# A change to a kernel

A Trainium2 kernel in raw Bass. Each change is traced through the code before it is run; then its result is given, and at the end why.

## The inputs

The reference program's inputs, by name, type and shape:

~~~text
x: float32 [16, 256, 256]
ctx_512: float32 [16, 256, 128]
L0_attn_Wq: float32 [256, 256]
L0_attn_Wk: float32 [256, 256]
L0_attn_Wv: float32 [256, 256]
L0_attn_lambda_params: float32 [4]
L0_attn_g1: float32 [256]
L0_attn_g2: float32 [16]
L0_attn_g3: float32 [256]
L0_attn_W1: float32 [256, 256]
L0_attn_W2: float32 [256, 256]
L0_xattn_Wq: float32 [256, 256]
L0_xattn_bq: float32 [256]
L0_xattn_Wk: float32 [128, 256]
L0_xattn_bk: float32 [256]
L0_xattn_Wv: float32 [128, 256]
L0_xattn_bv: float32 [256]
L0_ffn_wi: float32 [1024, 256]
L0_ffn_bi: float32 [1024]
L0_ffn_wo: float32 [256, 1024]
L0_ffn_bo: float32 [256]
L0_ffn_lora_A: float32 [8, 16, 256]
L0_ffn_lora_B: float32 [8, 1024, 16]
L0_ffn_gate_w: float32 [8, 256]
L0_ffn_gate_b: float32 [8]
~~~

## The kernel

This version passes the check below. Parts that the changes do not touch are left out, as marked.

~~~python
from contextlib import ExitStack
import numpy as np
import concourse.bass as bass
from concourse import mybir
F32 = mybir.dt.float32
F32R = mybir.dt.float32r
BF16 = mybir.dt.bfloat16
ALU = mybir.AluOpType
ACT = mybir.ActivationFunctionType
AX_X = mybir.AxisListType.X
P = 128
UNITS = 16
T = 256
TT = T // P
D = 256
KD = D // P
H, HD = 16, 16
GT = P // H
GROUPS = T // GT
# ... lines 20 to 27 left out
SLOT_FULL = 16 * (UNITS // 2)
class Unit:
    def __init__(self, pair, offset, least):
        self.pair, self.offset = pair, offset
        self.index = 2 * pair + offset
        self.slot = offset % 2
        self.turn = pair + offset // 2
        self.least = least
    def has(self, back):
        return self.least >= back
    def before(self, back):
        return Unit(self.pair, self.offset - back, self.least - back)
def nth(u, per_unit, k, loops=0):
    return u.index * per_unit + (k + loops * UNITS * per_unit)
def landed(u, dmas=1, loops=0):
    return u.turn * (16 * dmas) + 16 * dmas + loops * SLOT_FULL * dmas
def over_units(eng, units, stages):
    last = max(lag for lag, _ in stages)
    deepest = 4 if last <= 2 else 6
    assert last + 2 <= deepest and units % 2 == 0
    def step(t, pair=None):
        for lag, emit in stages:
            if pair is not None:
                emit(Unit(pair, t - lag, deepest - lag))
            elif 0 <= t - lag < units:
                emit(Unit(0, t - lag, t - lag))
    for t in range(deepest):
        step(t)
    with eng.Fori(deepest // 2, units // 2) as pair:
        for t in range(2):
            step(t, pair)
    for t in range(units, units + last):
        step(t)
def decoder(nc, x, ctx_512, Wq, Wk, Wv, lam, g1, g2, g3, W1, W2,
            xWq, xbq, xWk, xbk, xWv, xbv, wi, bi, wo, bo, lora_A, lora_B, gate_w, gate_b, out):
    assert x.shape == (UNITS, T, D)
    with ExitStack() as ctx:
        names = set()
        def sb(name, shape, dt=F32, where=ctx):
            return where.enter_context(nc.sbuf_tensor(name, shape, dt))
        def sem(name):
            assert name not in names
            names.add(name)
            return ctx.enter_context(nc.semaphore(name))
        bank = [ctx.enter_context(nc.psum_tensor(f"bank{i}", [P, 512], F32)) for i in range(8)]
# ... lines 73 to 82 left out
        lbT = pair("lbT", [P, FF])
        gwT = pair("gwT", [P, KD, P])
        identf = sb("identf", [P, P])
        identb = sb("identb", [P, P], BF16)
        g1c = sb("g1c", [P, KD])
# ... lines 88 to 94 stand in the diff
        bqbk = sb("bqbk", [P, 1])
        bqk = sb("bqk", [P, 1])
        qfac = sb("qfac", [P, 1])
        slotmask = sb("slotmask", [P, GT])
        tril = sb("tril", [P, EX, EX])
        mhalf = sb("mhalf", [P, GROUPS])
        qkv_d = nc.dram_tensor("qkv_scratch", (3, UNITS, T, D), F32).ap()
        w_d = nc.dram_tensor("attn_scratch", (UNITS, T, D), F32).ap()
        x1_d = nc.dram_tensor("x1_scratch", (UNITS, T, D), F32).ap()
        x2_d = nc.dram_tensor("x2_scratch", (UNITS, T, D), F32).ap()
# ... lines 105 to 107 left out
        with ExitStack() as a:
            n_in = sb("n_in", [P, 2, D], F32, a)
            nat = {"q": n_in}
            for key in ("k", "v", "w1", "w2", "xq"):
                nat[key] = sb("n_" + key, [P, 2, D], F32, a)
# ... lines 113 to 124 left out
            g2raw = sb("g2raw", [P, H, HD], F32, a)
# ... lines 126 to 131 left out
        s_w = {k: sem("w_" + k) for k in ("early", "late", "small")}
# ... lines 133 to 151 left out
        with ExitStack() as a:
            xin = sb("xin", [P, 2, TT, D], F32, a)
            a_st = sb("a_st", [P, 2, TT, 6], F32, a)
            a_mv = sb("a_mv", [P, 2, TT, 2], F32, a)
            a_ve = sb("a_ve", [P, 2, TT], F32, a)
            a_rs = sb("a_rs", [P, 2, TT], F32, a)
            a_xn = sb("a_xn", [P, 2, TT, D], F32, a)
            a_xT = [pair(f"a_xT{i}", [P, KD, T], a) for i in range(2)]
            a_neg = sb("a_neg", [P, 2, 512], F32, a)
            a_exp = sb("a_exp", [P, 2, 512], F32, a)
            a_elu = sb("a_elu", [P, 2, 512], F32, a)
            a_out = sb("a_out", [P, 2, TT, 3 * D], F32, a)
        a_qk, a_v, a_negd, a_expd = sem("a_qk"), sem("a_v"), sem("a_negd"), sem("a_expd")
        a_elud, a_fin, a_vcopy = sem("a_elud"), sem("a_fin"), sem("a_vcopy")
        with ExitStack() as a:
            h_k = sb("h_k", [P, 2, 512], F32, a)
            h_v = sb("h_v", [P, 2, 512], F32, a)
            h_q = sb("h_q", [P, 2, 512], F32, a)
# ... lines 170 to 185 stand in the diff
            m_x = sb("m_x", [P, 2, TT, D], F32, a)
            m_sq = sb("m_sq", [P, TT, D], F32, a)
            m_ss = sb("m_ss", [P, TT * H], F32, a)
            m_ms = sb("m_ms", [P, TT * H], F32, a)
            m_rh = sb("m_rh", [P, TT * H], F32, a)
# ... lines 191 to 235 left out
        c_cturned, c_chi, c_clo = sem("c_cturned"), sem("c_chi"), sem("c_clo")
        c_cnhi, c_cnlo = sem("c_cnhi"), sem("c_cnlo")
        c_u, c_uhi, c_ulo = sem("c_u"), sem("c_uhi"), sem("c_ulo")
        c_s, c_mxd, c_mrd, c_nbd, c_pd, c_invd = sem("c_s"), sem("c_mxd"), sem("c_mrd"), sem("c_nbd"), sem("c_pd"), sem("c_invd")
        c_pturned, c_phi, c_plo = sem("c_pturned"), sem("c_phi"), sem("c_plo")
# ... lines 241 to 246 stand in the diff
            f_ve = sb("f_ve", [P, 2, TT], F32, a)
            f_rs = sb("f_rs", [P, 2, TT], F32, a)
            f_xn = sb("f_xn", [P, 2, TT, D], F32, a)
            f_xT = [pair(f"f_xT{i}", [P, KD, T], a) for i in range(2)]
            f_lT = sb("f_lT", [P, T], F32, a)
# ... lines 252 to 271 left out
            f_h1 = sb("f_h1", [P, 2, 512], F32, a)
            f_h2 = sb("f_h2", [P, 2, 512], F32, a)
            f_hs = sb("f_hs", [P, 2, 512], F32, a)
            f_hT = [pair(f"f_hT{i}", [P, FT, T], a) for i in range(2)]
            f_y = sb("f_y", [P, 2, TT, D], F32, a)
# ... lines 277 to 283 stand in the diff
        def blocks(key, rows, k):
            return [nat[key][:, m, k * P:(k + 1) * P] for m in rows]
        jobs = []
        for k in range(KD):
            jobs.append((blocks("q", (0, 1), k) + blocks("k", (0, 1), k), wqkvT, (k, 0, 512), k))
        for k in range(KD):
            jobs.append((blocks("v", (0, 1), k), wqkvT, (k, 512, 768), k))
        for key, dst in (("w1", w1T), ("w2", w2T)):
            jobs.append((blocks(key, (0, 1), 0) + blocks(key, (0, 1), 1), dst, None, None))
# ... lines 293 to 296 left out
        for j in range(0, FT, 2):
            jobs.append((blocks("wo", (0, 1), j) + blocks("wo", (0, 1), j + 1), woT, ("rows", j), None))
# ... lines 299 to 303 left out
        def target(part, at):
            if at is None:
                return part[:, :, :].rearrange("p a b -> p (a b)")
            if at[0] == "rows":
                return part[:, at[1]:at[1] + 2, :].rearrange("p a b -> p (a b)")
# ... lines 309 to 321 stand in the diff
            loads = [(nat["q"][:, m, :], Wq.rearrange("(h e) f -> e h f", e=HD)[8 * m:8 * m + 8]) for m in range(2)]
            loads += [(nat[k], w.rearrange("(m p) f -> p m f", p=P)) for k, w in
                      (("k", Wk), ("v", Wv), ("w1", W1), ("w2", W2), ("xq", xWq), ("xk", xWk), ("xv", xWv))]
            for dst, src in loads:
                sp.dma_start(dst if len(dst.shape) < 3 else dst[:, :, :], src).then_inc(s_w["early"], 16)
            small = [(g1c[:, :], g1.rearrange("(k p) -> p k", p=P)),
# ... lines 328 to 334 stand in the diff
                     (bqc[:, :], xbq.rearrange("(k p) -> p k", p=P)),
                     (bkc[:, :], xbk.rearrange("(k p) -> p k", p=P))]
            for dst, src in small:
                sp.dma_start(dst, src, allow_slow_non_contiguous=True).then_inc(s_w["small"], 16)
            sp.wait_ge(s_gclear, 1)
# ... lines 340 to 344 left out
            for dst, src in late:
                sp.dma_start(dst, src).then_inc(s_w["late"], 16)
            assert (len(loads), len(small), len(late)) == (N_EARLY, N_SMALL, N_LATE)
            sp.wait_ge(s_foldlo, 3)
            sp.wait_ge(s_wlo, len(jobs))
            def load_x(u):
                if u.has(2):
                    sp.wait_ge(ln_norm, nth(u, 1, -1, 0))
                apart(sp)
                sp.dma_start(xin[:, u.slot], x_t[u.index]).then_inc(ln_in[u.slot], 16)
            def store_qkv(u):
                sp.wait_ge(a_fin, nth(u, 2 * 3, 6))
                sp.wait_ge(a_vcopy, nth(u, 1, 1))
                for s in range(3):
                    sp.dma_start(tiles(qkv_d[s])[u.index],
                                 a_out[:, u.slot, :, s * D:(s + 1) * D]).then_inc(a_stored[u.slot], 16)
            over_units(sp, UNITS, [(0, load_x), (2, store_qkv)])
            for i in range(2):
                sp.wait_ge(a_stored[i], 3 * SLOT_FULL)
            def regroup(u, s):
                return qkv_d[s, u.index].rearrange("(g t) (h e) -> t h g e", t=GT, e=HD)
            def load_kv(u):
                if u.has(2):
                    sp.wait_ge(h_part["k"][3], nth(u, 1, -1))
                    sp.wait_ge(h_part["v"][3], nth(u, 1, -1))
                apart(sp)
                for dst, s, landing in ((h_k, 1, h_kin), (h_v, 2, h_vin)):
                    sp.dma_start(dst[:, u.slot].rearrange("p (g e) -> p g e", e=HD), regroup(u, s)).then_inc(landing[u.slot], 16)
            def load_q(u):
                if u.has(2):
                    sp.wait_ge(h_part["q"][3], nth(u, 1, -1))
                apart(sp)
                sp.dma_start(h_q[:, u.slot].rearrange("p (g e) -> p g e", e=HD), regroup(u, 0)).then_inc(h_qin[u.slot], 16)
            def store_w(u):
                sp.wait_ge(h_wd, nth(u, 1, 1))
# ... lines 380 to 386 stand in the diff
                if u.has(2):
                    sp.wait_ge(m_n1d, nth(u, 1, -1))
                    sp.wait_ge(m_xad, nth(u, 1, -1))
                apart(sp)
                sp.dma_start(m_w[:, u.slot], tiles(w_d)[u.index]).then_inc(m_in[u.slot], 16)
                sp.dma_start(m_x[:, u.slot], x_t[u.index]).then_inc(m_in[u.slot], 16)
            def store_x1(u):
                sp.wait_ge(m_yd, nth(u, 1, 1))
                apart(sp)
                sp.dma_start(x1_t[u.index], m_y[:, u.slot]).then_inc(stored[u.slot], 16)
            over_units(sp, UNITS, [(0, load_w), (2, store_x1)])
            for i in range(2):
                sp.wait_ge(stored[i], 2 * SLOT_FULL)
            def load_xc(u):
                if u.has(2):
                    sp.wait_ge(c_xbd, nth(u, 1, -1))
                    apart(sp)
                    sp.wait_ge(ln_norm, nth(u, 1, -1, 1))
                    apart(sp)
                    sp.wait_ge(c_cnlo, nth(u, 1, -1))
                    apart(sp)
                    sp.wait_ge(c_cturned, nth(u, 1, -1))
                apart(sp)
                sp.dma_start(c_x[:, u.slot], x1_t[u.index]).then_inc(ln_in[u.slot], 16)
                sp.dma_start(c_c[:, u.slot], ctx_t[u.index]).then_inc(c_cin[u.slot], 16)
            def store_x2(u):
                sp.wait_ge(c_yd, nth(u, 2, 2))
                apart(sp)
                sp.dma_start(x2_t[u.index], c_y[:, u.slot]).then_inc(stored[u.slot], 16)
# ... lines 416 to 421 stand in the diff
                    apart(sp)
                    sp.wait_ge(f_xbd, nth(u, 1, -1))
                apart(sp)
                sp.dma_start(f_x[:, u.slot], x2_t[u.index]).then_inc(ln_in[u.slot], 16)
            def store_out(u):
                sp.wait_ge(f_yd, nth(u, 2, 2))
                apart(sp)
                sp.dma_start(out_t[u.index], f_y[:, u.slot]).then_inc(stored[u.slot], 16)
            over_units(sp, UNITS, [(0, load_x2), (4, store_out)])
            for i in range(2):
                sp.wait_ge(stored[i], 4 * SLOT_FULL)
        def product(pe, acc, left, right, first=True, last=True, skip=False):
            for n, (a, b) in enumerate(((1, 0), (0, 1), (0, 0))):
# ... lines 435 to 438 left out
        def _(pe):
            pe.wait_ge(s_const, 1)
            pe.wait_ge(s_w["early"], 16 * N_EARLY)
            for n, (blks, _, _, _) in enumerate(jobs):
                if n == EARLY:
                    pe.wait_ge(s_w["late"], 16 * N_LATE)
                if n >= 4:
                    pe.wait_ge(s_stage, n - 3)
                for i, b in enumerate(blks):
# ... lines 448 to 471 left out
            def turn(dst, tile):
                for k in range(KD):
                    for i in range(TT):
                        ins = pe.transpose(dst[:, k * T + i * P:k * T + (i + 1) * P],
# ... lines 476 to 501 left out
            over_units(pe, UNITS, [(2, project), (1, turn_x)])
            pe.wait_ge(a_elud, 2 * UNITS)
            pe.wait_ge(a_vcopy, UNITS)
            PAIRS = [(2, 0), (0, 2), (1, 1), (1, 0), (0, 1), (0, 0)]
            def grouped(acc, wide, parts):
# ... lines 507 to 529 stand in the diff
                if u.has(2):
                    pe.wait_ge(m_lo, nth(u, 1, -1))
                turn(bank[u.slot], m_a2[:, u.slot]).then_inc(m_turned, 1)
            def hidden(u):
                pe.wait_ge(m_lo, nth(u, 1, 1))
# ... lines 535 to 552 left out
            over_units(pe, UNITS, [(2, hidden), (1, turn_attn), (2, mixed)])
            pe.wait_ge(m_yd, UNITS)
            def turn_cx(u):
                pe.wait_ge(c_cin[u.slot], landed(u))
# ... lines 557 to 605 left out
            over_units(pe, UNITS, [(2, scores), (1, turn_cx), (2, turn_p), (2, value), (1, queries), (2, crossed)])
            pe.wait_ge(c_yd, 2 * UNITS)
# ... lines 608 to 612 left out
            def adapters_in(u):
# ... lines 614 to 617 left out
                for n, w in enumerate((gwT, laT)):
# ... lines 619 to 682 left out
            over_units(pe, UNITS, [(2, adapters_in), (3, hidden_a), (2, turn_logits), (4, fed(0)),
                                   (3, hidden_b), (2, turn_masks), (1, turn_f), (4, fed(1))])
        @block.scalar
        def _(act):
            act.wait_ge(s_w["small"], 16 * N_SMALL)
            for n, (blks, _, _, k) in enumerate(jobs):
# ... lines 689 to 692 left out
                act.activation(stage[:, n % 2, 0:width], bank[n % 4][:, 0:width], ACT.Copy,
                               scale=g1c[:, k:k + 1] if k is not None else 1.0).then_inc(s_stage, 1)
            act.wait_ge(s_fold, 1)
            act.activation(flat(xqT[:, :, :]), bank[4][:, :], ACT.Copy).then_inc(s_foldc, 1)
            act.activation(flat(xkT[:, :, :]), bank[5][:, 0:2 * C], ACT.Copy).then_inc(s_foldc, 1)
            act.wait_ge(s_lam, 1)
            act.activation(lexp[:, :], lprod[:, :], ACT.Exp).then_inc(s_lamexp, 1)
            act.wait_ge(s_foldm, 1)
            act.activation(flat(mT[0][:, :, :]), bank[6][:, 0:2 * C], ACT.Copy).then_inc(s_folde, 1)
            act.activation(wbkrow[:, :], bank[7][:, 0:D], ACT.Copy).then_inc(s_folde, 1)
            act.activation(bqbk[:, :], bank[7][:, D:D + 1], ACT.Copy).then_inc(s_folde, 1)
            act.activation(bqk[:, :], bank[7][:, D + 8:D + 9], ACT.Copy).then_inc(s_folde, 1)
            act.activation(xwv[0][:, :], nat["xv"][:, 0, :], ACT.Copy).then_inc(s_folde, 1)
            act.wait_ge(s_foldlo, 3)
            act.wait_ge(s_wlo, len(jobs))
            def a_split(u):
                act.wait_ge(ln_turned, nth(u, 1, 1, 0))
                if u.has(2):
                    act.wait_ge(a_v, nth(u, 1, -1))
                act.activation(flat(a_xT[u.slot][0][:, :, :]), bank[4 * u.slot][:, :], ACT.Copy).then_inc(ln_hi, 1)
            def a_exps(u):
                for i in range(TT):
                    b = bank[4 * u.slot + 1 + i]
                    act.wait_ge(a_qk, nth(u, 2, i + 1))
                    act.activation(a_neg[:, i], b[:, :], ACT.Relu, scale=-1.0).then_inc(a_negd, 1)
                    act.wait_ge(a_negd, nth(u, 2, i + 1))
                    if u.has(1):
                        act.wait_ge(a_elud, nth(u, 2, i - 1))
                    act.activation(a_exp[:, i], a_neg[:, i], ACT.Exp, scale=-1.0).then_inc(a_expd, 1)
                act.wait_ge(a_v, nth(u, 1, 1))
                if u.has(2):
                    act.wait_ge(a_stored[u.slot], u.turn * 48)
                act.activation(a_out[:, u.slot, :, 2 * D:3 * D],
                               bank[4 * u.slot + 3][:, :].rearrange("p (i d) -> p i d", i=TT),
                               ACT.Copy).then_inc(a_vcopy, 1)
            over_units(act, UNITS, [(2, a_exps), (1, a_split)])
# ... lines 729 to 767 stand in the diff
                act.wait_ge(m_in[u.slot], landed(u, 2))
                if u.has(1):
                    act.wait_ge(m_ssd, nth(u, 1, 0))
                act.activation(flat(m_sq[:, :, :]), flat(m_w[:, u.slot]), ACT.Square).then_inc(m_sqd, 1)
            def m_squares3(u):
# ... lines 773 to 778 left out
            def m_split(u):
# ... lines 780 to 782 left out
                act.activation(flat(m_aT[u.slot][0][:, :, :]), bank[u.slot][:, :], ACT.Copy).then_inc(m_hi, 1)
# ... lines 784 to 788 left out
            over_units(act, UNITS, [(1, m_squares), (2, m_gelus), (1, m_squares3), (1, m_split)])
            for i in range(2):
                act.wait_ge(stored[i], 2 * SLOT_FULL)
            def c_context(u):
# ... lines 793 to 795 left out
                act.activation(c_cT[u.slot][0][:, :], bank[1][:, 0:T], ACT.Copy).then_inc(c_chi, 1)
            def c_split(u):
# ... lines 798 to 800 left out
                act.activation(flat(c_xT[u.slot][0][:, :, :]), bank[0][:, :], ACT.Copy).then_inc(ln_hi, 1)
            def c_exps(u):
# ... lines 803 to 806 left out
                for i in range(TT):
                    act.activation(c_p[:, i], bank[3][:, i * T:(i + 1) * T], ACT.Exp, bias=c_nb[:, i:i + 1],
                                   accum_out=c_sum[:, i:i + 1]).then_inc(c_pd, 1)
            def c_psplit(u):
# ... lines 811 to 813 left out
                act.activation(flat(c_pT[0][:, :, :]), bank[4][:, :], ACT.Copy).then_inc(c_phi, 1)
            def c_osplit(u):
# ... lines 816 to 818 left out
                act.activation(c_oT[0][:, :], bank[5][:, 0:T], ACT.Copy).then_inc(c_ohi, 1)
            over_units(act, UNITS, [(1, c_context), (2, c_exps), (1, c_split), (2, c_psplit), (2, c_osplit)])
            for i in range(2):
                act.wait_ge(stored[i], 3 * SLOT_FULL)
            def f_split(u):
# ... lines 824 to 826 left out
                act.activation(flat(f_xT[u.slot][0][:, :, :]), bank[0][:, :], ACT.Copy).then_inc(ln_hi, 1)
            def f_adapters(u):
# ... lines 829 to 831 left out
                act.activation(f_lT[:, :], bank[1][:, 0:T], ACT.Copy).then_inc(f_lTd, 1)
                if u.has(2):
                    act.wait_ge(f_adm, nth(u, 3, -3))
                act.activation(f_a[:, u.slot], bank[1][:, T:2 * T], ACT.Copy).then_inc(f_ad_, 1)
            def f_exps(u):
# ... lines 837 to 839 left out
                act.activation(flat(f_ex[:, :, :]), flat(f_sh[:, :, :]), ACT.Exp).then_inc(f_exd, 1)
            def relus(u, j, ready, out_slot, done, back):
                act.wait_ge(ready, nth(u, 4, j + 1))
                if j >= 2 or u.has(1):
                    act.wait_ge(f_hsd, nth(u, 4, j - 1))
                for c in range(2):
                    f = 2 * j + c
                    ins = act.activation(out_slot[:, j % 2, c * T:(c + 1) * T], bank[4 + j][:, c * T:(c + 1) * T],
                                         ACT.Relu, bias=bic[:, f:f + 1])
                ins.then_inc(done, 1)
# ... lines 850 to 859 left out
            over_units(act, UNITS, [(2, f_adapters), (3, relus_a), (2, f_exps), (3, relus_b), (1, f_split)])
        @block.vector
        def _(dve):
# ... lines 863 to 865 left out
            dve.wait_ge(s_w["small"], 16 * N_SMALL)
            dve.tensor_tensor(lprod[:, :], lamt[:, 0:4:2], lamt[:, 1:4:2], ALU.mult).then_inc(s_lam, 1)
            dve.wait_ge(s_small, 1)
            for k in range(2):
                ins = dve.tensor_scalar(bkwide[:, k, :], onesw[:, :], bkc[:, k:k + 1], None, ALU.mult)
            ins.then_inc(s_small, 1)
            for h in range(H):
                dve.tensor_scalar(g2row[:, h, :], g2raw[:, 0, :], 1.0 - LAMBDA_INIT, None, ALU.mult)
            for n, (blks, dst, at, k) in enumerate(jobs):
                width = len(blks) * P
                dve.wait_ge(s_stage, n + 1)
                dve.tensor_copy(target(dst[0], at), stage[:, n % 2, 0:width]).then_inc(s_whi, 1)
                if n % 2:
                    dve.wait_ge(s_whi, n + 1)
                    dve.wait_ge(s_wlo, n)
                    dve.tensor_tensor(target(dst[1], at), stage[:, n % 2, 0:width],
                                      target(dst[0], at).bitcast(F32), ALU.subtract).then_inc(s_wlo, 1)
            dve.wait_ge(s_lamexp, 1)
            dve.tensor_tensor(ldiff[:, :], lexp[:, 1:2], lexp[:, 0:1], ALU.subtract).then_inc(s_lam, 1)
            dve.wait_ge(s_lam, 2)
            dve.tensor_scalar(qfac[:, :], ldiff[:, :], LAMBDA_INIT, HEAD_SCALE, ALU.subtract, ALU.mult).then_inc(s_foldlo, 1)
            dve.wait_ge(s_folde, 5)
            dve.tensor_tensor(flat(mT[1][:, :, :]), bank[6][:, 0:2 * C], flat(mT[0][:, :, :]).bitcast(F32),
                              ALU.subtract).then_inc(s_foldlo, 1)
            dve.tensor_tensor(xwv[1][:, :], nat["xv"][:, 0, :], xwv[0][:, :].bitcast(F32), ALU.subtract).then_inc(s_foldlo, 1)
            dve.wait_ge(s_foldlo, 3)
            dve.wait_ge(s_wlo, len(jobs))
            def moments(u, loops, src, st, mv):
                dve.wait_ge(ln_in[u.slot], landed(u, 1, loops))
                for i in range(TT):
                    ins = dve.bn_stats(st[:, u.slot, i, :], src[:, u.slot, i, :])
                ins.then_inc(ln_stats, 1)
                dve.wait_ge(ln_stats, nth(u, 1, 1, loops))
                apart(dve)
# ... lines 900 to 902 left out
            def normalise(u, loops, src, mv, rs, dst):
                dve.wait_ge(ln_rstd, nth(u, 1, 1, loops))
                for i in range(TT):
                    ins = dve.tensor_scalar(dst[:, u.slot, i, :], src[:, u.slot, i, :], mv[:, u.slot, i, 0:1],
                                            rs[:, u.slot, i:i + 1], ALU.subtract, ALU.mult)
                ins.then_inc(ln_norm, 1)
            def low(u, hi_done, hi, lo, src, done, loops=0):
                dve.wait_ge(hi_done, nth(u, 1, 1, loops))
                dve.tensor_tensor(lo, src, hi.bitcast(F32), ALU.subtract).then_inc(done, 1)
# ... lines 912 to 920 left out
            def a_elus(u):
                for i in range(TT):
                    dve.wait_ge(a_expd, nth(u, 2, i + 1))
                    if u.has(1):
                        dve.wait_ge(a_fin, nth(u, 6, 3 * i - 3))
                    dve.scalar_tensor_tensor(out=a_elu[:, i], in0=bank[4 * u.slot + 1 + i][:, :], scalar=0.0,
                                             in1=a_exp[:, i], op0=ALU.max, op1=ALU.add).then_inc(a_elud, 1)
            over_units(dve, UNITS, [(1, a_moments), (2, a_elus), (1, a_normalise), (1, a_low)])
            for i in range(2):
                dve.wait_ge(a_stored[i], 3 * SLOT_FULL)
            def rest(u, key, src, dst, r):
                dve.wait_ge(h_part[key][0], nth(u, 1, 1))
                if u.has(1):
                    dve.wait_ge(h_part[key][3], nth(u, 1, 0))
                dve.tensor_tensor(h_r[:, r], src, dst[:, 0], ALU.subtract).then_inc(h_part[key][1], 1)
# ... lines 936 to 967 stand in the diff
                dve.wait_ge(m_sqd, nth(u, 1, 1))
                if u.has(1):
                    dve.wait_ge(m_msd, nth(u, 1, 0))
                dve.tensor_reduce(m_ss[:, :], m_sq[:, :, :].rearrange("p i (h e) -> p (i h) e", e=HD),
                                  AX_X, ALU.add).then_inc(m_ssd, 1)
            def m_heads(u):
                dve.wait_ge(m_rhd, nth(u, 1, 1))
                wide = m_rh[:, :].rearrange("p (n o) -> p n o", o=1).broadcast_to([P, TT * H, HD])
                dve.tensor_tensor(m_n1[:, :, :].rearrange("p i (h e) -> p (i h) e", e=HD),
                                  m_w[:, u.slot].rearrange("p i (h e) -> p (i h) e", e=HD), wide, ALU.mult).then_inc(m_n1d, 1)
# ... lines 978 to 980 left out
                for i in range(TT):
                    ins = dve.tensor_tensor(m_at[:, i], m_n1[:, i], g2row[:, :, :].rearrange("p h e -> p (h e)"), ALU.mult)
                ins.then_inc(m_atd, 1)
            def m_third(u):
                dve.wait_ge(m_r3d, nth(u, 1, 1))
                dve.wait_ge(m_s3d, nth(u, 2, 2))
                for i in range(TT):
                    ins = dve.scalar_tensor_tensor(out=m_t3[:, i], in0=m_at[:, i], scalar=m_r3[:, i:i + 1],
                                                   in1=g3row[:, :], op0=ALU.mult, op1=ALU.mult)
# ... lines 990 to 992 left out
            def m_gsplit(u):
# ... lines 994 to 999 left out
                dve.tensor_tensor(lo, m_g[:, u.slot], hi.bitcast(F32), ALU.subtract).then_inc(m_glo, 1)
# ... lines 1001 to 1006 left out
            over_units(dve, UNITS, [(1, m_sums), (2, m_gsplit), (1, m_heads), (1, m_third), (1, m_low), (2, m_residual)])
# ... lines 1008 to 1023 left out
            def c_usplit(u):
# ... lines 1025 to 1029 left out
                dve.scalar_tensor_tensor(out=c_uT[u.slot][1][:, :], in0=bank[2][:, 0:T], scalar=bqk[:, 0:1],
                                         in1=c_uT[u.slot][0][:, :].bitcast(F32), op0=ALU.add,
                                         op1=ALU.subtract).then_inc(c_ulo, 1)
            def c_max(u):
# ... lines 1034 to 1042 left out
                dve.scalar_tensor_tensor(out=c_nb[:, :], in0=c_r[:, u.slot], scalar=bqbk[:, 0:1], in1=c_mr[:, :],
                                         op0=ALU.add, op1=ALU.subtract).then_inc(c_nbd, 1)
# ... lines 1045 to 1050 left out
            def c_residual(u):
# ... lines 1052 to 1056 left out
                for i in range(TT):
                    dve.scalar_tensor_tensor(out=c_y[:, u.slot, i], in0=bank[6 + u.slot][:, i * D:(i + 1) * D],
                                             scalar=c_inv[:, i:i + 1], in1=c_xb[:, u.slot, i],
                                             op0=ALU.mult, op1=ALU.add).then_inc(c_yd, 1)
            over_units(dve, UNITS, [(1, c_moments), (2, c_max), (1, c_clow), (1, c_normalise), (2, c_plow),
# ... lines 1062 to 1076 left out
                ins.then_inc(chain["sem"], 1)
                dve.wait_ge(chain["sem"], nth(u, LINKS, chain["n"]))
            def f_shift(u):
                chain["n"] = 0
                dve.wait_ge(f_lturned, nth(u, 1, 1))
                link(u, dve.tensor_tensor(f_lg[:, :, :], bank[1][:, 0:TT * P].rearrange("p (i e) -> p i e", i=TT)[:, :, 0:EX],
                                          gbrow[:, :].rearrange("p (o e) -> p o e", o=1).broadcast_to([P, TT, EX]), ALU.add))
                link(u, dve.tensor_reduce(f_mx[:, :], f_lg[:, :, :], AX_X, ALU.max))
                dve.tensor_tensor(f_sh[:, :, :], f_lg[:, :, :],
                                  f_mx[:, :].rearrange("p (i o) -> p i o", o=1).broadcast_to([P, TT, EX]),
                                  ALU.subtract).then_inc(f_top1, 1)
            def f_rank(u):
# ... lines 1089 to 1091 left out
                ins = dve.tensor_tensor(f_sc[:, :, :], f_ex[:, :, :],
                                        f_iv[:, :].rearrange("p (i o) -> p i o", o=1).broadcast_to([P, TT, EX]), ALU.mult)
                link(u, ins)
                for i in range(TT):
                    mine = f_sc[:, i, :].rearrange("p (e o) -> p e o", o=1).broadcast_to([P, EX, EX])
                    other = f_sc[:, i, :].rearrange("p (o j) -> p o j", o=1).broadcast_to([P, EX, EX])
# ... lines 1098 to 1100 left out
                for i in range(TT):
                    ins = dve.tensor_tensor(f_eq[:, i], f_eq[:, i], tril[:, :, :], ALU.mult)
# ... lines 1103 to 1110 left out
                for m in range(2):
                    for i in range(TT):
                        ins = dve.tensor_scalar(f_m[:, m, i],
                                                f_rk[:, i, :].rearrange("p (e o) -> p e o", o=1).broadcast_to([P, EX, R]),
                                                float(m), None, ALU.is_equal)
                    ins.then_inc(f_md, 1)
                link(u, dve.scalar_tensor_tensor(out=flat(f_top[:, :, :]), in0=flat(f_rk[:, :, :]), scalar=1.5,
                                                 in1=flat(f_sc[:, :, :]), op0=ALU.is_lt, op1=ALU.mult))
# ... lines 1119 to 1121 left out
                if u.has(1):
                    dve.wait_ge(f_bod, nth(u, 1, 0))
                link(u, dve.tensor_scalar(f_vs2[:, :], f_vs[:, u.slot], 2.0, None, ALU.mult))
                assert chain["n"] == LINKS
                dve.memset(f_iv[:, 0:1], 0.0).then_inc(f_top2, 1)
            def f_masked(u):
# ... lines 1128 to 1131 left out
                for m in range(2):
                    dve.tensor_tensor(f_ad[:, m], f_a[:, u.slot], bank[2][:, m * T:(m + 1) * T], ALU.mult).then_inc(f_adm, 1)
                dve.wait_ge(f_adm, nth(u, 3, 2))
                dve.tensor_tensor(f_ad[:, 1], f_ad[:, 1], f_ad[:, 0], ALU.subtract).then_inc(f_adm, 1)
# ... lines 1136 to 1141 left out
                dve.tensor_tensor(lo, flat(f_ad[:, :, :]), hi.bitcast(F32), ALU.subtract).then_inc(f_adlo, 1)
            def hidden_split(j):
                def emit(u):
# ... lines 1145 to 1150 left out
                    dve.tensor_tensor(lo, f_hs[:, j % 2], hi.bitcast(F32), ALU.subtract).then_inc(f_hlo, 1)
# ... lines 1152 to 1156 left out
            def f_residual(i):
                def emit(u):
                    dve.wait_ge(f_vkd, nth(u, 1, 1))
                    dve.wait_ge(f_o, nth(u, 2, i + 1))
                    if i == 0:
                        dve.wait_ge(f_xbd, nth(u, 1, 1))
                        if u.has(2):
                            dve.wait_ge(stored[u.slot], u.turn * 16 + 3 * SLOT_FULL)
                    dve.scalar_tensor_tensor(out=f_y[:, u.slot, i], in0=bank[3][:, i * D:(i + 1) * D],
                                             scalar=f_vk[:, u.slot, i:i + 1], in1=f_xb[:, u.slot, i],
                                             op0=ALU.mult, op1=ALU.add).then_inc(f_yd, 1)
                return emit
            over_units(dve, UNITS, [(1, f_moments), (3, f_keep), (2, f_shift), (3, hidden_split(0)), (1, f_normalise),
# ... lines 1170 to 1173 left out
        def _(pool):
            pool.memset(identf[:, :], 0.0).then_inc(s_cleared, 1)
            pool.memset(tril[:, :, :], 1.0).then_inc(s_cleared, 1)
            pool.memset(slotmask[:, :], 1.0).then_inc(s_cleared, 1)
# ... lines 1178 to 1182 left out
            pool.affine_select(out=slotmask[:, :], in_=slotmask[:, :], compare_op=ALU.is_ge, fill=0.0, base=0,
                               pattern=[[-H, GT]], channel_multiplier=1).then_inc(s_cleared, 1)
            pool.wait_ge(s_cleared, 4)
            pool.affine_select(out=slotmask[:, :], in_=slotmask[:, :], compare_op=ALU.is_gt, fill=0.0, base=H,
                               pattern=[[H, GT]], channel_multiplier=-1)
            pool.wait_ge(s_const, 1)
            pool.tensor_copy(identb[:, :], identf[:, :])
            for n, (blks, dst, at, k) in enumerate(jobs):
                if n % 2 == 0:
# ... lines 1192 to 1195 left out
                    pool.tensor_tensor(target(dst[1], at), stage[:, n % 2, 0:width],
                                       target(dst[0], at).bitcast(F32), ALU.subtract).then_inc(s_wlo, 1)
            pool.wait_ge(s_foldlo, 3)
            pool.wait_ge(s_wlo, len(jobs))
            def rstd(u, step_sem, ready, src, scale, add, tmp, out_ap, width, done, loops=0):
                pool.wait_ge(*ready)
                apart(pool)
                pool.tensor_scalar(tmp, src, scale, add, ALU.mult, ALU.add).then_inc(step_sem, 1)
                pool.wait_ge(step_sem, nth(u, 1, 1, loops))
                pool.tensor_tensor(out_ap, tmp, mhalf[:, 0:width], ALU.pow).then_inc(done, 1)
            def a_rstds(u):
# ... lines 1207 to 1210 left out
            def a_final(u):
                for i in range(TT):
                    pool.wait_ge(a_elud, nth(u, 2, i + 1))
                    if i == 0 and u.has(2):
                        pool.wait_ge(a_stored[u.slot], u.turn * 48)
                    apart(pool)
# ... lines 1217 to 1238 stand in the diff
                if u.has(1):
                    pool.wait_ge(m_n1d, nth(u, 1, 0))
                rstd(u, m_msd, (m_ssd, nth(u, 1, 1)), m_ss[:, :], 1.0 / HD, RMS_EPS, m_ms[:, :], m_rh[:, :], TT * H, m_rhd)
            def m_rthird(u):
                if u.has(1):
# ... lines 1244 to 1254 left out
            over_units(pool, UNITS, [(1, m_rheads), (1, m_rthird), (1, m_sum)])
# ... lines 1256 to 1262 left out
            def c_natural(u):
                pool.wait_ge(c_cin[u.slot], landed(u))
# ... lines 1265 to 1267 left out
                apart(pool)
                pool.tensor_scalar(hi, flat(c_c[:, u.slot]), 1.0, 0.0, ALU.mult, ALU.add).then_inc(c_cnhi, 1)
                pool.wait_ge(c_cnhi, nth(u, 1, 1))
                pool.tensor_tensor(lo, flat(c_c[:, u.slot]), hi.bitcast(F32), ALU.subtract).then_inc(c_cnlo, 1)
            def c_products(u):
# ... lines 1273 to 1275 left out
                for i in range(TT):
                    ins = pool.tensor_tensor(c_rr[:, i], c_xn[:, u.slot, i], wbkrow[:, :], ALU.mult)
# ... lines 1278 to 1280 left out
                pool.wait_ge(ln_in[u.slot], landed(u, 1, 1))
# ... lines 1282 to 1284 left out
            over_units(pool, UNITS, [(1, c_rstds), (1, c_natural), (1, c_products)])
# ... lines 1286 to 1300 left out
            def f_bias(u):
                pool.wait_ge(f_top2, nth(u, 1, 1))
                apart(pool)
                for i in range(TT):
                    ins = pool.tensor_scalar(f_bo[:, i], borow[:, :], f_vs2[:, i:i + 1], 0.0, ALU.mult, ALU.add)
                ins.then_inc(f_bod, 1)
                pool.wait_ge(f_bod, nth(u, 1, 1))
                pool.wait_ge(ln_in[u.slot], landed(u, 1, 2))
# ... lines 1309 to 1314 stand in the diff
        "L0_attn_g2", "L0_attn_g3", "L0_attn_W1", "L0_attn_W2", "L0_xattn_Wq", "L0_xattn_bq", "L0_xattn_Wk",
        "L0_xattn_bk", "L0_xattn_Wv", "L0_xattn_bv", "L0_ffn_wi", "L0_ffn_bi", "L0_ffn_wo", "L0_ffn_bo",
        "L0_ffn_lora_A", "L0_ffn_lora_B", "L0_ffn_gate_w", "L0_ffn_gate_b"]
def kernel(**inputs):
    import numpy as _np
# ... lines 1320 to 1332 left out
~~~

## The check

Each version is built for the chip and then run in the instruction-level simulator with its race detector on. The run must end, and the outputs must be finite and agree with the reference within bounds. A version can fail by a data race, a semaphore race, a deadlock, NaN or inf, wrong values, a read of memory that it has not written, or a refusal by the build. The simulator fills memory that was never written with NaN and refuses most reads of bytes that still belong to an earlier tile.

## Change 1, to the kernel above

~~~diff
--- before.py
+++ after.py
@@ -88,7 +88,6 @@
         g2row = sb("g2row", [P, H, HD])
         g3row = sb("g3row", [P, D])
         bvrow = sb("bvrow", [P, D])
-        borow = sb("borow", [P, D])
         gbrow = sb("gbrow", [P, EX])
         bic = sb("bic", [P, FT])
         wbkrow = sb("wbkrow", [P, D])
@@ -170,16 +169,18 @@
             h_kp = sb("h_kp", [P, 3, 512], BF16, a)
             h_qp = sb("h_qp", [P, 3, 512], BF16, a)
             h_vp = sb("h_vp", [P, 2, 3, 512], BF16, a)
-            h_mp = sb("h_mp", [P, 3, 512], BF16, a)
-            h_r = sb("h_r", [P, 4, 512], F32, a)
-            h_kd = sb("h_kd", [P, 2, 3, GROUPS, GT, HD], BF16, a)
-            h_qd = sb("h_qd", [P, 2, 3, GROUPS, GT, HD], BF16, a)
+            h_mp = sb("h_mp", [P, 2, 3, 512], BF16, a)
+            h_r = sb("h_r", [P, 3, 512], F32, a)
             h_w = sb("h_w", [P, 512], F32, a)
+            h_wide = sb("h_wide", [P, 2, 2, 3, GT, 512], BF16, a)
+            h_kd, h_qd = h_wide[:, 0], h_wide[:, 1]
         h_kin = [sem(f"h_kin{i}") for i in range(2)]
         h_vin = [sem(f"h_vin{i}") for i in range(2)]
         h_qin = [sem(f"h_qin{i}") for i in range(2)]
         h_part = {k: [sem(f"h_{k}_{s}") for s in ("p1", "rest", "p2", "p3")] for k in "kvqm"}
-        h_kdd, h_qdd = sem("h_kdd"), sem("h_qdd")
+        h_zeroed = sem("h_zeroed")
+        h_kdd = [sem(f"h_kdd{i}") for i in range(2)]
+        h_qdd = [sem(f"h_qdd{i}") for i in range(2)]
         h_kv, h_out, h_wd = sem("h_kv"), sem("h_out"), sem("h_wd")
         with ExitStack() as a:
             m_w = sb("m_w", [P, 2, TT, D], F32, a)
@@ -241,6 +242,7 @@
         c_o, c_ohi, c_olo = sem("c_o"), sem("c_ohi"), sem("c_olo")
         c_f, c_yd = sem("c_f"), sem("c_yd")
         with ExitStack() as a:
+            borow = sb("borow", [P, D], F32, a)
             f_x = sb("f_x", [P, 2, TT, D], F32, a)
             f_st = sb("f_st", [P, 2, TT, 6], F32, a)
             f_mv = sb("f_mv", [P, 2, TT, 2], F32, a)
@@ -277,7 +279,7 @@
         f_la, f_lTd, f_ad_, f_lturned = sem("f_la"), sem("f_lTd"), sem("f_acopied"), sem("f_lturned")
         f_top1, f_exd, f_top2, f_vsd, f_md = sem("f_top1"), sem("f_exd"), sem("f_top2"), sem("f_vsd"), sem("f_md")
         f_mT, f_adm, f_adhi, f_adlo = sem("f_mT"), sem("f_adm"), sem("f_adhi"), sem("f_adlo")
-        f_bod, f_vs2d, f_xbd = sem("f_bod"), sem("f_vs2d"), sem("f_xbd")
+        f_bod, f_xbd = sem("f_bod"), sem("f_xbd")
         f_base, f_more = sem("f_base"), sem("f_more")
         f_h1d, f_h2d, f_hsd, f_hhi, f_hlo = sem("f_h1d"), sem("f_h2d"), sem("f_hsd"), sem("f_hhi"), sem("f_hlo")
         f_vkd, f_o, f_yd = sem("f_vkd"), sem("f_o"), sem("f_yd")
@@ -309,13 +311,17 @@
             if at[0] == "flat":
                 return part[:, at[1]:at[1] + 512]
             return part[:, at[0], at[1]:at[2]]
-        N_EARLY, N_SMALL, N_LATE = 9, 10, 12
+        N_EARLY, N_SMALL, N_LATE = 9, 9, 12
         f_chain = sem("f_chain")
         s_passed = sem("waits_passed")
         def apart(eng):
             eng.sem_inc(s_passed, 1)
         def flat(ap):
             return ap.rearrange("p a b -> p (a b)")
+        def by_e(ap):
+            return ap.rearrange("p (g e) -> p e g", e=HD)
+        def in_e(ap):
+            return ap.rearrange("p (e g) -> p e g", e=HD)
         block = ctx.enter_context(nc.Block())
         @block.sync
         def _(sp):
@@ -328,7 +334,6 @@
                      (lamt[:, :], lam.rearrange("(a n) -> a n", a=1).broadcast_to([P, 4])),
                      (g3row[:, :], g3.rearrange("(a n) -> a n", a=1).broadcast_to([P, D])),
                      (bvrow[:, :], xbv.rearrange("(a n) -> a n", a=1).broadcast_to([P, D])),
-                     (borow[:, :], bo.rearrange("(a n) -> a n", a=1).broadcast_to([P, D])),
                      (gbrow[:, :], gate_b.rearrange("(a n) -> a n", a=1).broadcast_to([P, EX])),
                      (g2raw[:, 0, :], g2.rearrange("(a n) -> a n", a=1).broadcast_to([P, HD])),
                      (bic[:, :], bi.rearrange("(k p) -> p k", p=P)),
@@ -380,7 +385,24 @@
                 apart(sp)
                 sp.dma_start(w_d[u.index].rearrange("(g t) (h e) -> t h g e", t=GT, e=HD),
                              h_w[:, :].rearrange("p (g e) -> p g e", e=HD)).then_inc(stored[u.slot], 16)
-            over_units(sp, UNITS, [(0, load_kv), (1, load_q), (3, store_w)])
+            def spread(u, wide, parts, landing):
+                for t in range(GT):
+                    rows = slice(t * H, (t + 1) * H)
+                    sp.dma_start(wide[rows, u.slot, :, t, :], parts[rows]).then_inc(landing[u.slot], 16)
+            def spread_k(u):
+                sp.wait_ge(h_part["k"][3], nth(u, 1, 1))
+                if u.has(2):
+                    sp.wait_ge(h_kv, nth(u, 1, -1))
+                apart(sp)
+                spread(u, h_kd, h_kp, h_kdd)
+            def spread_q(u):
+                sp.wait_ge(h_part["q"][3], nth(u, 1, 1))
+                if u.has(2):
+                    sp.wait_ge(h_out, nth(u, 1, -1))
+                apart(sp)
+                spread(u, h_qd, h_qp, h_qdd)
+            sp.wait_ge(h_zeroed, UNITS)
+            over_units(sp, UNITS, [(0, load_kv), (0, load_q), (2, spread_q), (1, spread_k), (4, store_w)])
             for i in range(2):
                 sp.wait_ge(stored[i], 1 * SLOT_FULL)
             def load_w(u):
@@ -416,6 +438,7 @@
             over_units(sp, UNITS, [(0, load_xc), (2, store_x2)])
             for i in range(2):
                 sp.wait_ge(stored[i], 3 * SLOT_FULL)
+            sp.dma_start(borow[:, :], bo.rearrange("(a n) -> a n", a=1).broadcast_to([P, D])).then_inc(s_w["small"], 16)
             def load_x2(u):
                 if u.has(2):
                     sp.wait_ge(ln_norm, nth(u, 1, -1, 2))
@@ -507,23 +530,23 @@
                 for g in range(GROUPS):
                     for n, (a, b) in enumerate(PAIRS):
                         ins = pe.matmul(acc[:, g * HD:(g + 1) * HD],
-                                        wide[:, a, g].rearrange("p t e -> p (t e)"),
+                                        wide[:, a].rearrange("p t c -> p (t c)")[:, g:GT * 512:GROUPS],
                                         parts[:, b, g * HD:(g + 1) * HD],
                                         start=n == 0, stop=n == len(PAIRS) - 1)
                 return ins
             def heads_kv(u):
-                pe.wait_ge(h_kdd, nth(u, 3, 3))
+                pe.wait_ge(h_kdd[u.slot], landed(u, GT))
                 pe.wait_ge(h_part["v"][3], nth(u, 1, 1))
                 if u.has(2):
                     pe.wait_ge(h_part["m"][1], nth(u, 1, -1))
                 grouped(bank[u.slot], h_kd[:, u.slot], h_vp[:, u.slot]).then_inc(h_kv, 1)
             def heads_out(u):
-                pe.wait_ge(h_qdd, nth(u, 3, 3))
+                pe.wait_ge(h_qdd[u.slot], landed(u, GT))
                 pe.wait_ge(h_part["m"][3], nth(u, 1, 1))
                 if u.has(2):
                     pe.wait_ge(h_wd, nth(u, 1, -1))
-                grouped(bank[2 + u.slot], h_qd[:, u.slot], h_mp).then_inc(h_out, 1)
-            over_units(pe, UNITS, [(3, heads_out), (2, heads_kv)])
+                grouped(bank[2 + u.slot], h_qd[:, u.slot], h_mp[:, u.slot]).then_inc(h_out, 1)
+            over_units(pe, UNITS, [(2, heads_kv), (3, heads_out)])
             pe.wait_ge(h_wd, UNITS)
             def turn_attn(u):
                 pe.wait_ge(m_a2d, nth(u, 1, 1))
@@ -729,39 +752,39 @@
             for i in range(2):
                 act.wait_ge(a_stored[i], 3 * SLOT_FULL)
             def part1(key, dst, src):
-                act.activation(dst[:, 0], src, ACT.Copy).then_inc(h_part[key][0], 1)
+                act.activation(dst, src, ACT.Copy).then_inc(h_part[key][0], 1)
             def part2(u, key, dst, r):
                 act.wait_ge(h_part[key][1], nth(u, 1, 1))
                 act.activation(dst[:, 1], h_r[:, r], ACT.Copy).then_inc(h_part[key][2], 1)
             def kv_parts(u):
                 act.wait_ge(h_kin[u.slot], landed(u))
                 if u.has(1):
-                    act.wait_ge(h_kdd, nth(u, 3, 0))
-                part1("k", h_kp, h_k[:, u.slot])
+                    act.wait_ge(h_kdd[u.before(1).slot], landed(u.before(1), GT))
+                part1("k", in_e(h_kp[:, 0]), by_e(h_k[:, u.slot]))
                 act.wait_ge(h_vin[u.slot], landed(u))
                 if u.has(2):
                     act.wait_ge(h_kv, nth(u, 1, -1))
-                part1("v", h_vp[:, u.slot], h_v[:, u.slot])
+                part1("v", h_vp[:, u.slot, 0], h_v[:, u.slot])
                 part2(u, "k", h_kp, 0)
                 part2(u, "v", h_vp[:, u.slot], 1)
             def q_parts(u):
                 act.wait_ge(h_qin[u.slot], landed(u))
                 if u.has(1):
-                    act.wait_ge(h_qdd, nth(u, 3, 0))
-                part1("q", h_qp, h_q[:, u.slot])
-                part2(u, "q", h_qp, 2)
+                    act.wait_ge(h_qdd[u.before(1).slot], landed(u.before(1), GT))
+                part1("q", in_e(h_qp[:, 0]), by_e(h_q[:, u.slot]))
+                part2(u, "q", h_qp, 0)
             def m_parts(u):
                 act.wait_ge(h_kv, nth(u, 1, 1))
-                if u.has(1):
-                    act.wait_ge(h_out, nth(u, 1, 0))
-                part1("m", h_mp, bank[u.slot][:, :])
-                part2(u, "m", h_mp, 3)
+                if u.has(2):
+                    act.wait_ge(h_out, nth(u, 1, -1))
+                part1("m", h_mp[:, u.slot, 0], bank[u.slot][:, :])
+                part2(u, "m", h_mp[:, u.slot], 2)
             def w_copy(u):
                 act.wait_ge(h_out, nth(u, 1, 1))
                 if u.has(1):
                     act.wait_ge(stored[u.before(1).slot], landed(u.before(1)))
                 act.activation(h_w[:, :], bank[2 + u.slot][:, :], ACT.Copy).then_inc(h_wd, 1)
-            over_units(act, UNITS, [(1, kv_parts), (2, q_parts), (3, w_copy), (2, m_parts)])
+            over_units(act, UNITS, [(4, w_copy), (1, kv_parts), (1, q_parts), (2, m_parts)])
             for i in range(2):
                 act.wait_ge(stored[i], 1 * SLOT_FULL)
             def m_squares(u):
@@ -936,32 +959,16 @@
             def part3(u, key, dst, r):
                 dve.wait_ge(h_part[key][2], nth(u, 1, 1))
                 dve.tensor_tensor(dst[:, 2], h_r[:, r], dst[:, 1], ALU.subtract).then_inc(h_part[key][3], 1)
-            def spread(u, key, wide, src, done):
-                for part, ready in enumerate((0, 2, 3)):
-                    dve.wait_ge(h_part[key][ready], nth(u, 1, 1))
-                    for t in range(GT):
-                        ins = dve.tensor_scalar(wide[:, part, :, t, :],
-                                                src[:, part].rearrange("p (g e) -> p g e", e=HD),
-                                                slotmask[:, t:t + 1], None, ALU.mult)
-                    ins.then_inc(done, 1)
-            def spread_k(u):
-                if u.has(2):
-                    dve.wait_ge(h_kv, nth(u, 1, -1))
-                spread(u, "k", h_kd[:, u.slot], h_kp, h_kdd)
-            def spread_q(u):
-                if u.has(2):
-                    dve.wait_ge(h_out, nth(u, 1, -1))
-                spread(u, "q", h_qd[:, u.slot], h_qp, h_qdd)
             def k_part3(u):
                 part3(u, "k", h_kp, 0)
             def q_part3(u):
-                part3(u, "q", h_qp, 2)
+                part3(u, "q", h_qp, 0)
             def m_rest(u):
                 dve.wait_ge(h_kv, nth(u, 1, 1))
-                rest(u, "m", bank[u.slot][:, :], h_mp, 3)
+                rest(u, "m", bank[u.slot][:, :], h_mp[:, u.slot], 2)
             def m_part3(u):
-                part3(u, "m", h_mp, 3)
-            over_units(dve, UNITS, [(2, q_part3), (2, spread_q), (2, m_rest), (1, k_part3), (2, m_part3), (1, spread_k)])
+                part3(u, "m", h_mp[:, u.slot], 2)
+            over_units(dve, UNITS, [(1, k_part3), (1, q_part3), (2, m_rest), (2, m_part3)])
             for i in range(2):
                 dve.wait_ge(stored[i], 1 * SLOT_FULL)
             def m_sums(u):
@@ -1217,22 +1224,29 @@
                     for lo, hi, fac in ((0, P, HEAD_SCALE), (P, D, qfac[:, 0:1]), (D, 2 * D, 1.0)):
                         pool.tensor_scalar(a_out[:, u.slot, i, lo:hi], a_elu[:, i, lo:hi], -1.0, fac,
                                            ALU.add, ALU.mult).then_inc(a_fin, 1)
-            over_units(pool, UNITS, [(1, a_rstds), (2, a_final)])
+            ZEROS = 2 * 3 * GT * 512 // UNITS
+            wide_flat = h_wide[:, :, :, :, :, :].rearrange("p a s n t c -> p (a s n t c)").bitcast(F32)
+            def h_zero(u):
+                apart(pool)
+                pool.memset(wide_flat[:, bass.ds(u.index * ZEROS, ZEROS)], 0.0).then_inc(h_zeroed, 1)
+            over_units(pool, UNITS, [(1, a_rstds), (2, a_final), (2, h_zero)])
             for i in range(2):
                 pool.wait_ge(a_stored[i], 3 * SLOT_FULL)
             def rest(u, key, src, dst, r):
                 pool.wait_ge(h_part[key][0], nth(u, 1, 1))
-                if u.has(1):
-                    pool.wait_ge(h_part[key][3], nth(u, 1, 0))
-                pool.tensor_tensor(h_r[:, r], src, dst[:, 0], ALU.subtract).then_inc(h_part[key][1], 1)
+                if key == "q":
+                    pool.wait_ge(h_part["k"][3], nth(u, 1, 1))
+                elif u.has(1):
+                    pool.wait_ge(h_part["q" if key == "k" else "v"][3], nth(u, 1, 0))
+                pool.tensor_tensor(r, src, dst, ALU.subtract).then_inc(h_part[key][1], 1)
             def h_rests(u):
-                rest(u, "k", h_k[:, u.slot], h_kp, 0)
-                rest(u, "v", h_v[:, u.slot], h_vp[:, u.slot], 1)
+                rest(u, "k", by_e(h_k[:, u.slot]), in_e(h_kp[:, 0]), in_e(h_r[:, 0]))
+                rest(u, "v", h_v[:, u.slot], h_vp[:, u.slot, 0], h_r[:, 1])
                 pool.wait_ge(h_part["v"][2], nth(u, 1, 1))
                 pool.tensor_tensor(h_vp[:, u.slot, 2], h_r[:, 1], h_vp[:, u.slot, 1], ALU.subtract).then_inc(h_part["v"][3], 1)
             def h_qrest(u):
-                rest(u, "q", h_q[:, u.slot], h_qp, 2)
-            over_units(pool, UNITS, [(1, h_rests), (2, h_qrest)])
+                rest(u, "q", by_e(h_q[:, u.slot]), in_e(h_qp[:, 0]), in_e(h_r[:, 0]))
+            over_units(pool, UNITS, [(1, h_rests), (1, h_qrest)])
             for i in range(2):
                 pool.wait_ge(stored[i], 1 * SLOT_FULL)
             def m_rheads(u):
@@ -1309,6 +1323,7 @@
                 if u.has(2):
                     pool.wait_ge(f_yd, nth(u, 2, -2))
                 pool.tensor_tensor(flat(f_xb[:, u.slot]), flat(f_bo[:, :, :]), flat(f_x[:, u.slot]), ALU.add).then_inc(f_xbd, 1)
+            pool.wait_ge(s_w["small"], 16 * (N_SMALL + 1))
             over_units(pool, UNITS, [(1, f_rstds), (3, f_sums(0)), (3, f_sums(1)), (3, f_sums(2)), (3, f_sums(3)),
                                      (2, f_bias)])
 _INS = ["x", "ctx_512", "L0_attn_Wq", "L0_attn_Wk", "L0_attn_Wv", "L0_attn_lambda_params", "L0_attn_g1",
~~~

### Trace

1. The hunks, in order.
   - `borow` leaves the persistent SBUF set.
   - `h_mp` gains a slot dimension and `h_r` shrinks to 3. `h_kd`/`h_qd` become views of a new last tensor `h_wide`. `h_zeroed` is added, and `h_kdd`/`h_qdd` become per-slot pairs.
   - `borow` is allocated first in the FFN scope, and `f_vs2d` goes.
   - `N_SMALL` becomes 9. `by_e` and `in_e` are added.
   - SP: the `borow` load leaves `small`. `spread_k`/`spread_q` become DMAs, with a wait on `h_zeroed` and new lags. `borow` is loaded before the FFN.
   - PE: the stationary operand is strided, the waits count DMAs, and `h_mp` is taken by slot.
   - ACT: the k and q parts are written in e-major order, with new waits and lags.
   - DVE: the masked `spread` is removed.
   - Pool: `h_zero` runs inside the first phase. `rest` gets new waits, and `s_w["small"]` is waited on before the FFN.

2. Space. The old wide pair is 2 tensors of 2*3*32*8*16 bf16, 49152 bytes each, 98304 together. The new `h_wide` is 2*2*3*8*512*2 = 98304. `h_mp` grows by 3072 and `h_r` shrinks by 2048, so the scope grows by 1024. The persistent set loses 1024 with `borow`, and the FFN scope gains it back. Nothing grows in total.

3. Layout of the DMA spread. `wide[rows, u.slot, :, t, :]` is [16, 3, 512] and `parts[rows]` is [16, 3, 512]. Rows t*16 to t*16+15 match the old `slotmask` column t. The PE slice `[:, g:GT * 512:GROUPS]` over 4096 columns at step 32 gives 128 columns, at t*512 + e*32 + g. `in_e` writes c = e*32 + g, so the columns are (t, e) as before. The partition comes from dim 0 alone. This closes.

4. DMA counts. `spread` issues 8 DMAs of 16 on `landing[u.slot]`, 128 per turn. `landed(u, GT)` for unit 0 is 128, for unit 2 it is 256, and for unit 15 (turn 7) 1024. The waits are for the full count, which is what the Trainium skill's DMA page requires. Overwriting `h_kp` for unit u+1 waits on `h_kdd[u.before(1).slot]` at `landed(u.before(1), GT)`, so the source has been read. This closes.

5. Shared `h_r[:, 0]`. The "q" rest of u waits for k's last part of u. The "k" rest of u waits for q's last part of u-1. ACT and DVE run k before q. `h_r[:, 1]` waits on v of u-1 and `h_r[:, 2]` on m of u-1. Each reuse is held.

6. Can the new lags deadlock? At step u+2 SP waits for q's part 3 of u, which is made by ACT, Pool and DVE at step u+1. Its `h_out` wait on u-2 needs `m_parts(u-2)` at ACT step u and `w_copy(u-4)` at step u. ACT `w_copy(u)` at step u+4 needs `store_w(u-1)`, which is SP step u+3. `kv_parts(u+1)` at step u+2 needs `spread_k(u)` from SP step u+1. No cycle is found.

7. Who zeroes `h_wide`, and when? `over_units(pool, UNITS, [(1, a_rstds), (2, a_final), (2, h_zero)])` does it in the first phase, while `xin` to `a_out` are live. The `h_*` tensors are allocated in a fresh `with ExitStack() as a:` after that of `xin` has closed, so both scopes begin at the same base. Question: does `h_wide` start beyond the end of the first phase's buffers?
   - First scope: `xin` 4096; `a_st` 96, `a_mv` 32, `a_ve` 16, `a_rs` 16; `a_xn` 4096; two pairs `a_xT`, each with hi and lo of 2048, 8192; `a_neg`, `a_exp`, `a_elu` 12288. So `a_out` starts at 28832. It is 2*2*768*4 = 12288 and ends at 41120.
   - Head scope before `h_wide`: `h_k`, `h_v`, `h_q` 12288; `h_kp`, `h_qp` 6144; `h_vp` 6144; `h_mp` 6144; `h_r` 6144; `h_w` 2048. The sum is 38912.
   
   `h_wide` starts at 38912 and `a_out` ends at 41120, an overlap of 2208 bytes. Small alignment padding on the four little tensors would only enlarge it. The body of `pair` is left out, but `a_xT[u.slot][0]` is used as the hi of a hi/lo pair of the given shape.

8. Which accesses meet there? `a_out[:, 1, 1, :]` starts at 28832 + 3*3072 = 38048, so columns 216 to 767 of slot 1, i = 1 lie inside `h_wide`. `ZEROS` = 2*3*8*512/16 = 1536 fp32, or 6144 bytes, so `h_zero` of index 0 covers all 2208 overlapping bytes. Later indices start at 38912 + 6144 = 45056, beyond `a_out`.

9. Is `h_zero(0)` ordered with unit 1's writers of slot 1? Pool's own `a_final(1)` is issued at the next step. ACT's v copy of unit 1 writes `a_out[:, u.slot, :, 2 * D:3 * D]`, which for i = 1 is bytes 40096 to 41119. Its waits are `a_v` for unit 1 and, only with `u.has(2)`, `a_stored`; unit 1 has none. The preceding exps wait on `a_qk`, `a_negd` and `a_elud`. DVE's `a_elus(1)` waits on `a_fin` increments of unit 0, made by `a_final(0)`, ahead of `h_zero(0)`.
   - In the other direction `h_zero` holds only `apart(pool)`, a plain increment of `s_passed`, and the memset. Pool's earlier wait in `a_final(0)` is `a_elud` for unit 0, which does not cover ACT's v copy of unit 1.
   
   Nothing orders the Pool memset with that ACT write, so this is a data race on bytes 40096 to 41119.

10. What follows if the race were ignored? The `a_out` writes of units 1, 3, ..., 15 land after the zeros and stay in the first 2208 bytes of `h_wide`: slot 0, part 0 of `h_kd`, t = 0, 1 and a little of t = 2. The spread writes only rows t*16 to t*16+15 of each, so the other rows keep old data and on a chip `heads_kv` multiplies them. On a chip values would be wrong or NaN, but later than the race.

11. Remaining places. `borow` is loaded after `stored` reaches `3 * SLOT_FULL`, and Pool waits for 16*10 on `s_w["small"]` before `f_bias`. The h phase's SP waits for `h_zeroed` at 16 before spreading. Neither shows a fault of its own.

12. Ranking. The earliest fault is the unordered overlap between `h_zero(0)` and unit 1's v copy into `a_out`, in the first phase. It stands on every schedule as an unordered pair. The corrupted zeros come after it, in the head phase. The forecast is a data race reported by the detector.

Verdict before the run: it fails with a data race (chance of passing: 5 in 100).

### Result

The version failed with a data race.

~~~text
RaceCondition: Single-core race (core 0)
WRITE(a_out) without proper synchronization with prior op WRITE(h_wide) which is Pool instruction #33, but this WRITE is only synchronized with Pool instructions through #26.
Prior Instruction I-9127 :  PL Memset out=[dt.float32@h_wide_set:[[24576, 128], [1, 1536]]] mode=Const constant=0  update:S[h_zeroed]++1
Current Instruction I-6479 : ACT Activation wait:S[a_v]>=2 out=[dt.float32@a_out_set+2048:[[3072, 128], [768, 2], [1, 256]]] in=[dt.float32@bank7_set:[[512, 128], [1, 512]], 0, 1, 0] func=ActivationFunctionType.Copy  update:S[a_vcopy]++1
~~~

## Trying a fix

Steps 7 to 9 found this fault. The prior write, Pool #33, is `h_zero(0)`, the `[1, 1536]` memset of `h_wide`; the current one is unit 1's v copy into `a_out`, slot 1 (`S[a_v]>=2`), synchronized only through Pool #26. The zeros under `a_out` must come after `a_stored`; padding would cost space.

~~~diff
--- before.py
+++ after.py
@@ -402,5 +402,5 @@
                 apart(sp)
                 spread(u, h_qd, h_qp, h_qdd)
-            sp.wait_ge(h_zeroed, UNITS)
+            sp.wait_ge(h_zeroed, UNITS + 1)
             over_units(sp, UNITS, [(0, load_kv), (0, load_q), (2, spread_q), (1, spread_k), (4, store_w)])
             for i in range(2):
@@ -1225,12 +1225,15 @@
                         pool.tensor_scalar(a_out[:, u.slot, i, lo:hi], a_elu[:, i, lo:hi], -1.0, fac,
                                            ALU.add, ALU.mult).then_inc(a_fin, 1)
-            ZEROS = 2 * 3 * GT * 512 // UNITS
+            EDGE = 1024
+            ZEROS = (2 * 3 * GT * 512 - EDGE) // UNITS
             wide_flat = h_wide[:, :, :, :, :, :].rearrange("p a s n t c -> p (a s n t c)").bitcast(F32)
             def h_zero(u):
                 apart(pool)
-                pool.memset(wide_flat[:, bass.ds(u.index * ZEROS, ZEROS)], 0.0).then_inc(h_zeroed, 1)
+                pool.memset(wide_flat[:, bass.ds(u.index * ZEROS + EDGE, ZEROS)], 0.0).then_inc(h_zeroed, 1)
             over_units(pool, UNITS, [(1, a_rstds), (2, a_final), (2, h_zero)])
             for i in range(2):
                 pool.wait_ge(a_stored[i], 3 * SLOT_FULL)
+            apart(pool)
+            pool.memset(wide_flat[:, 0:EDGE], 0.0).then_inc(h_zeroed, 1)
             def rest(u, key, src, dst, r):
                 pool.wait_ge(h_part[key][0], nth(u, 1, 1))
~~~

The loop now zeroes from 38912 + 4096 = 43008, beyond `a_out` at 41120 even with small padding. Its 16 chunks of 1472 plus 1024 make 24576 columns, the whole of `h_wide`. The last memset follows every `a_out` store, and SP counts 17 increments, so no spread precedes it. SP reaches that wait without Pool needing it, so no cycle arises. The head phase has not yet been run and could hide another fault. Chance of passing: 80 in 100.

The patched version passed the check.

The run confirms in the simulator that the patched version passes; it was not run on a chip. The patch cures the fault: the shared bytes are zeroed after every `a_out` store. It gives up clearing the first 4096 bytes inside the first phase. By step 7's count, which rests on the left-out body of `pair`, only 552 of the 1024 `EDGE` columns are shared, so the other 472 wait longer than they need. The pass bears out that 1024 columns are enough.

## Why change 1 failed

The deciding rule, from the message, is that two writes to shared bytes by different engines need a synchronising path. Before the change, `h_kd` and `h_qd` were first written in the head phase, behind the waits for `a_stored` at `3 * SLOT_FULL`.

A chip would be harmed (not run). `a_out` data of odd units lands in `h_kd` slot 0 after the zeros. The spread DMAs fill only each `t`'s own 16 rows, so `heads_kv` would multiply the leftovers.

The trace in hindsight. Steps 7 to 9 decided it. Recounted without alignment padding, 28832, 41120, 38912, the 2208-byte overlap and bytes 40096 to 41119 all hold, and the reported pair is the one step 9 names.

Step 7 rested on the left-out body of `pair`, taken as hi and lo of 2048 bytes each, and on both scopes sharing a base. The message confirms that the two tensors overlap, though not the exact byte count. Step 9 did not trace `a_v` back through the left-out lines of PE; the message shows that no order with `h_zero(0)` came that way.

Step 10's later corruption was reached by no run. The patched version lacks it, since it clears the shared bytes after the last `a_out` data has been stored. The pass also supports steps 3 to 6 and 11, in the simulator only.

To carry over. When a write to a later scope's tensor is moved into an earlier phase, add up both scopes in bytes from their common base. Then, for every buffer of the earlier phase that reaches into that tensor, see that the moved write is ordered after the last access to the bytes they share. An order the other way would end the race, but a later write to the buffer would destroy the values.
